# A change to a kernel

A Trainium2 kernel in raw Bass. Each change is traced through the code before it is run; then its result is given, and at the end why.

## The inputs

From the reference program:

~~~python
kernel_name = 'mk_gnn_preln_d4_gnn_r16_9cd523'
~~~

The reference program's inputs, by name, type and shape:

~~~text
x: float32 [625, 512]
src: int32 [20000]
dst: int32 [20000]
edge_weight: float32 [20000]
node_vec1: float32 [625, 1]
L0_gnn_W_conv: float32 [512, 128]
L0_gnn_b_conv: float32 [128]
L0_gnn_W_lin: float32 [128, 512]
L0_gnn_b_lin: float32 [512]
L1_gnn_W_l: float32 [512, 512]
L1_gnn_W_r: float32 [512, 512]
L1_gnn_b: float32 [512]
L2_gnn_f_w1: float32 [64, 16]
L2_gnn_f_b1: float32 [16]
L2_gnn_f_w2: float32 [16, 16]
L2_gnn_f_b2: float32 [16]
L2_gnn_s1_w: float32 [4, 16, 512]
L2_gnn_s1_b: float32 [4, 512]
L2_gnn_b1_w: float32 [4, 16, 512]
L2_gnn_b1_b: float32 [4, 512]
L2_gnn_wq: float32 [4, 512, 512]
L2_gnn_bq: float32 [4, 512]
L2_gnn_wk: float32 [4, 512, 512]
L2_gnn_bk: float32 [4, 512]
L2_gnn_wv: float32 [4, 512, 512]
L2_gnn_bv: float32 [4, 512]
L2_gnn_wo: float32 [4, 512, 512]
L2_gnn_bo: float32 [4, 512]
L2_gnn_s2_w: float32 [4, 16, 512]
L2_gnn_s2_b: float32 [4, 512]
L2_gnn_b2_w: float32 [4, 16, 512]
L2_gnn_b2_b: float32 [4, 512]
L2_gnn_m_w1: float32 [4, 512, 512]
L2_gnn_m_b1: float32 [4, 512]
L2_gnn_m_w2: float32 [4, 512, 512]
L2_gnn_m_b2: float32 [4, 512]
L3_gnn_W_f: float32 [512, 4, 64]
L3_gnn_att_src_f: float32 [4, 64]
L3_gnn_att_dst_f: float32 [4, 64]
L3_gnn_bias_f: float32 [256]
L3_gnn_W_b: float32 [512, 4, 64]
L3_gnn_att_src_b: float32 [4, 64]
L3_gnn_att_dst_b: float32 [4, 64]
L3_gnn_bias_b: float32 [256]
L3_gnn_W_fuse: float32 [512, 512]
L3_gnn_b_fuse: float32 [512]
L3_gnn_bn_gamma: float32 [512]
L3_gnn_bn_beta: float32 [512]
~~~

## The kernel

This version passes the check below. Parts that the changes do not touch are left out, as marked.

~~~python
from contextlib import ExitStack
import numpy as np
import concourse.bass as bass
from concourse import mybir
F32 = mybir.dt.float32
F32R = mybir.dt.float32r
BF16 = mybir.dt.bfloat16
F16 = mybir.dt.float16
I32 = mybir.dt.int32
ALU = mybir.AluOpType
ACT = mybir.ActivationFunctionType
AX = mybir.AxisListType
P = 128
N = 625
NT = (N + P - 1) // P
NP = NT * P
TAIL = N - (NT - 1) * P
HALF = NP // 2
D = 512
KT = D // P
E = 20000
GROUP = 512
CH = GROUP // P
NG = (E + GROUP - 1) // GROUP
ELAST = E - (NG - 1) * GROUP
WIN = 40
PASS_MUL = 2 ** 16 // WIN + 1
assert all((i * PASS_MUL) >> 16 == i // WIN for i in range(NP + 1))
HOT = 4
assert NG % HOT == 0 and NT * 2 * WIN <= 512
ACCW = NP + WIN
BLOCKS = 4
HEADS = 4
DH = D // HEADS
L3H = 4
L3C = D // (2 * L3H)
NJ = 2 * L3H
NF = 32
C16 = 16
EPS = 1e-5
NOEDGE = -1e30
RING = 6
STAGE = 2
LAG = 3
PRE_BIG = ["src", "w", "base", "dst"] + [f"l0_{t}" for t in range(NT)] + ["z1", "cond", "hall"]
MID_BIG = ["degw", "degc", "agg"] + [f"l1_{t}" for t in range(NT)]
def norm_order(ln):
    return [f"c{ln}_0", f"c{ln}_1", f"t{ln}_0", f"c{ln}_2", f"t{ln}_1", f"c{ln}_3", f"t{ln}_2",
            f"c{ln}_4", f"t{ln}_3", f"t{ln}_4"]
def attention_order(scores_first):
    steps = []
    for k in range(HEADS * NT + LAG):
        scores = [("S", k)] if k < HEADS * NT else []
        kk = k - LAG
        turned = [("PV", kk // NT - 1)] if kk >= NT and kk % NT == 0 else []
        turned += [("T", kk)] if kk >= 0 else []
        steps += scores + turned if scores_first else turned + scores
    return steps + [("PV", HEADS - 1)]
ATT = attention_order(True)
ATT_ACT = attention_order(False)
IN_HEADS = (4, 6, 8, 10)
BLOCK_BIG = (norm_order(0) + [f"q{h}" for h in range(HEADS)] + [f"k{h}" for h in range(HEADS)]
             + [f"v{t}" for t in range(NT)] + [f"{a}{b}" for a, b in ATT] + norm_order(1)
             + [f"m{o}" for o in range(KT)])
L3_BIG = ([f"l3_{t}" for t in range(NT)] + [f"mt{t}" for t in range(NT)] + ["as"]
          + [f"am{j}" for j in range(NJ)] + ["vt"]
          + ["vb0"] + sum([[f"vb{j + 1}", f"va{j}"] if j < NJ - 1 else [f"va{j}"] for j in range(NJ)], [])
          + ["rec"] + [f"rb{k}" for k in range(KT)] + [f"f{o}" for o in range(KT)])
PRE_ROW = ["vec", "brow"] + [f"o{t}" for t in range(NT)]
MID_ROW = [f"z{t}" for t in range(NT)] + sum([[f"r{t}", f"a{t}"] for t in range(NT)], [])
BLOCK_ROW = [f"wo{t}" for t in range(NT)] + [f"m2_{t}" for t in range(NT)]
L3_ROW = [f"H{t}" for t in range(NT)] + sum([[f"P{j}a", f"P{j}b"] for j in range(NJ)], []) + [f"y{t}" for t in range(NT)]
NBIG, NROW = 3, 2
ROW_SPLIT = (3 * P, NP - 3 * P)
NE = 4
assert PRE_BIG.index("hall") == len(PRE_BIG) - 1 and PRE_BIG.index("hall") % NBIG == 2
BIG0 = {n: i for i, n in enumerate(PRE_BIG + MID_BIG)}
BIGB = len(BIG0)
BIGBLK = {n: BIGB + i for i, n in enumerate(BLOCK_BIG)}
BIG3 = {n: BIGB + BLOCKS * len(BLOCK_BIG) + i for i, n in enumerate(L3_BIG)}
ROW0 = {n: i for i, n in enumerate(PRE_ROW + MID_ROW)}
ROWB = len(ROW0)
ROWBLK = {n: ROWB + i for i, n in enumerate(BLOCK_ROW)}
ROW3 = {n: ROWB + BLOCKS * len(BLOCK_ROW) + i for i, n in enumerate(L3_ROW)}
assert len(BLOCK_BIG) % NBIG == 0 and len(BLOCK_ROW) % NROW == 0
Q_CONV, Q_LIN, Q_L, Q_R = 0, 1, 2, 2 + KT
RING_BLK = 2 + 2 * KT
PERBLK = 6 * KT
F_LOADS = 3 + 2 * 4
VECS = 3 * BLOCKS * KT + 4 * KT + 1
RING_L3 = RING_BLK + BLOCKS * PERBLK
S_COND = RING_BLK
S_BLK = S_COND + 4
S_PERBLK = PERBLK + 4
S_L3 = S_BLK + BLOCKS * S_PERBLK
assert PERBLK % RING == 0 and S_PERBLK % STAGE == 0
WQ, WK, WV, WO, W1, W2 = (KT * i for i in range(6))
LN_L1, LN_IN, LN_BLK = NT, 2 * NT, 3 * NT
LN_L3 = LN_BLK + NT + BLOCKS * 2 * NT
XN_L3 = LN_BLK + BLOCKS * 2 * NT
def wide(ap640):
    return ap640.rearrange("p (h n) -> p h n", h=2)
def build(nc, a, out):
    ctx = ExitStack()
    with ctx:
        def sb(name, shape, dt):
            return ctx.enter_context(nc.sbuf_tensor(name, shape, dt))
        def sem(name):
            return ctx.enter_context(nc.semaphore(name))
# ... lines 110 to 120 left out
        bias = sb("bias", [P, 3, D], F32)
# ... lines 122 to 162 left out
        yT = arena3[:, 0:2 * KT * NP].rearrange("p (s k n) -> p s k n", s=2, k=KT)
# ... lines 164 to 167 left out
        vrow = arena2[:, :].rearrange("p (s k n) -> p s k n", s=2, k=NT)
# ... lines 169 to 181 left out
        vbuf = acc[:, 6 * NP + 2 * D:6 * NP + 4 * D].rearrange("p (b n) -> p b n", b=2)
# ... lines 183 to 198 left out
        psum = ctx.enter_context(nc.psum_tensor("psum", [P, 2 * NBIG + NROW, D], F32))
        big = [psum[:, 2 * i:2 * i + 2, :] for i in range(NBIG)]
        row = [psum[:, 2 * NBIG + i, :] for i in range(NROW)]
        den_col = psum[:, 2 * NBIG + 1, D - NT * NJ:D]
        def bwide(u):
            return big[u % NBIG][:, :, 0:HALF]
        def bflat(u):
            return big[u % NBIG][:, :, :].rearrange("p h n -> p (h n)")[:, 0:NP]
        def scat(b):
            return big[b // 2][:, b % 2, 0:NT * 2 * WIN]
        def brow(u):
            return row[u % NROW][:, :]
        big_full = sem("big_full")
        big_read = sem("big_read")
        row_full = sem("row_full")
        row_read = sem("row_read")
        raw_ld = [sem(f"raw_ld{i}") for i in range(STAGE)]
        split_done = sem("split_done")
# ... lines 217 to 224 left out
        bias_ld = sem("bias_ld")
# ... lines 226 to 251 left out
        st_up = sem("st_up")
# ... lines 253 to 262 left out
        xb_up = sem("xb_up")
# ... lines 264 to 271 left out
        vhi_up = sem("vhi_up")
        vlo_up = sem("vlo_up")
# ... lines 274 to 307 left out
        def ld_count(n):
            dmas = {S_COND + i: 5 for i in range(4)}
            for b in range(BLOCKS):
                dmas |= {S_BLK + b * S_PERBLK + PERBLK + i: 5 for i in range(4)}
            return sum(16 * dmas.get(i, 1) for i in range(n % STAGE, n + 1, STAGE))
        LD_PERBLK = ld_count(S_BLK + S_PERBLK) - ld_count(S_BLK)
        def ringpart(m):
            return ringw[:, m % RING, 0, :], ringw[:, m % RING, 1, :]
        def wait_apart(eng, semaphore, value):
            eng.wait_ge(semaphore, value)
            if not isinstance(value, int):
                eng.nop(nofuse=True)
        block = ctx.enter_context(nc.Block())
        def item_used(eng, n):
            j, st = divmod(n, NT)
            if st < NT - 1:
                eng.wait_ge(p_used, j * (NT - 1) + st + 1)
            else:
                eng.wait_ge(row_full, ROW3[f"P{j}b"] + 1)
        def pool_l3(g, rstd_of, rest):
            def item(i):
                rest(S_L3 + i, ringpart(RING_L3 + i))
# ... lines 330 to 353 left out
            def item(i):
                high(S_L3 + i, ringpart(RING_L3 + i)[0])
# ... lines 356 to 377 left out
            def rows_high(name, rows):
                act.wait_ge(big_full, BIG3[name] + 1)
                act.activation(l3rows[0:rows, 0, :], bflat(BIG3[name])[0:rows, :], ACT.Copy).then_inc(l3hi_up, 1)
            def sums(j):
                mine, other = (j % 2) * L3C, (1 - j % 2) * L3C
                act.wait_ge(row_full, ROW3[f"P{j}b"] + 1)
                if j >= 2:
                    act.wait_ge(den_full, j - 1)
                for h in range(2):
                    act.activation(den_row[h][other:other + 1], brow(ROW3[f"P{j}{'ab'[h]}"])[other:other + 1, 0:ROW_SPLIT[h]], ACT.Copy).then_inc(den_up, 1)
                for h in range(2):
                    act.activation(comb[mine:mine + L3C, j // 2, h * ROW_SPLIT[0]:h * ROW_SPLIT[0] + ROW_SPLIT[h]],
                                   brow(ROW3[f"P{j}{'ab'[h]}"])[mine:mine + L3C, 0:ROW_SPLIT[h]], ACT.Copy).then_inc(row_read, 1)
# ... lines 391 to 393 left out
            def comb_high(k):
                act.wait_ge(big_read, BIG3[f"rb{k}"] + 1)
                act.activation(combT[:, 0, k, :], comb[:, k, :], ACT.Identity, bias=l3col[:, 0, k:k + 1]).then_inc(comb_hi_up, 1)
# ... lines 397 to 419 left out
                    def weight(k):
                        return [r[:, (k % 2) * w:(k % 2 + 1) * w] for r in ringpart(RING_L3 + 2 * d + k // 2)]
# ... lines 422 to 437 left out
            def spread(u, i, n):
                free_big(pe, u)
                pick = l3pick[0:n, i:i + 1].broadcast_to([n, P])
                wide_mm(pe, u, [(pick, l3rows[0:n, part, :]) for part in range(2)]).then_inc(big_full, 1)
# ... lines 442 to 451 left out
            def den_turn(j):
                at = (1 - j % 2) * L3C
                pe.wait_ge(den_up, 2 * j + 2)
                pe.wait_ge(row_read, ROW3[f"P{j}b"] + 1)
                for t in range(NT):
                    h, c = (0, t * P) if t < 3 else (1, t * P - ROW_SPLIT[0])
                    ins = pe.matmul(den_col[:, t * NJ + j:t * NJ + j + 1], den_row[h][at:at + 1, c:c + P], ident[at:at + 1, at:at + 1],
                                    start=True, stop=True, skip_group_check=True)
                ins.then_inc(den_full, 1)
# ... lines 461 to 526 left out
            def rows_rest(name, rows, nth):
                u = BIG3[name]
                dve.wait_ge(big_read, u)
                dve.wait_ge(l3hi_up, nth)
                dve.tensor_tensor(l3rows[0:rows, 1, :], bflat(u)[0:rows, :], f32(l3rows[0:rows, 0, :]), ALU.subtract).then_inc(big_read, 1)
# ... lines 532 to 551 left out
            def comb_rest(k):
                dve.wait_ge(comb_hi_up, k + 1)
                dve.scalar_tensor_tensor(combT[:, 1, k, :], comb[:, k, :], l3col[:, 0, k:k + 1], f32(combT[:, 0, k, :]),
                                         ALU.add, ALU.subtract).then_inc(comb_lo_up, 1)
            def second_branch(j):
                u = BIG3[f"vb{j}"]
                dve.wait_ge(big_full, u + 1)
                if j >= 2:
                    dve.wait_ge(big_read, BIG3[f"va{j - 2}"] + 1)
                dve.tensor_copy(wide(vbrow[j % 2]), bwide(u)).then_inc(big_read, 1)
# ... lines 562 to 608 left out
        def finish(sp):
            for t in range(NT):
                sp.wait_ge(row_read, ROW3[f"y{t}"] + 1)
                rows = TAIL if t == NT - 1 else P
                sp.dma_start(out[t * P:t * P + rows, :], x[0:rows, t, :]).then_inc(stored, 16)
            sp.wait_ge(stored, 16 * NT)
        @block.sync
        def _(sp):
# ... lines 617 to 628 left out
            def stage(n, src, it=0):
                if n >= STAGE:
                    sp.wait_ge(split_done, n - STAGE + 1 + it * S_PERBLK)
                to = raw[:, n % STAGE, :]
                if len(src.shape) == 3:
                    to = to.rearrange("p (k c) -> p k c", k=src.shape[1])
                sp.dma_start(to, src).then_inc(raw_ld[n % STAGE], 16)
            def stage_cond(n, w, b, it=0):
                sp.wait_ge(split_done, n - STAGE + 1 + it * S_PERBLK)
                for i in range(4):
                    sp.dma_start(raw[32 * i:32 * i + C16, n % STAGE, :], w).then_inc(raw_ld[n % STAGE], 16)
                sp.dma_start(raw[C16:P:32, n % STAGE, :], b.unsqueeze(0).broadcast_to([4, D])).then_inc(raw_ld[n % STAGE], 16)
            def columns(w, h):
                return w[:, h * P:(h + 1) * P].rearrange("(k p) c -> p k c", p=P)
# ... lines 643 to 656 left out
            assert v0 == VECS
            sp.dma_start(bias[:, 0, :], a["L0_gnn_b_lin"].partition_broadcast(P)).then_inc(col_ld, 16)
            sp.dma_start(bias[:, 1, :], a["L1_gnn_b"].partition_broadcast(P)).then_inc(col_ld, 16)
            for k in range(KT):
                stage(Q_L + k, a["L1_gnn_W_l"][k * P:(k + 1) * P, :])
            for k in range(KT):
                stage(Q_R + k, a["L1_gnn_W_r"][k * P:(k + 1) * P, :])
            with sp.Fori(0, BLOCKS) as it:
                for i, (w, b) in enumerate(conds):
                    stage_cond(S_COND + i, w[it], b[it], it)
                for q in (WQ, WK, WV, WO, W1, W2):
                    for i in range(KT):
                        src = columns(by_col[q][it], i) if q in by_col else by_row[q][it][i * P:(i + 1) * P, :]
                        stage(S_BLK + q + i, src, it)
            for i, (w, b) in enumerate(conds):
                stage_cond(S_L3 - 4 + i, w[BLOCKS - 1], b[BLOCKS - 1])
            for i, w in enumerate((a["L3_gnn_W_f"], a["L3_gnn_W_b"])):
# ... lines 674 to 678 left out
        def pool_l2(g, rstd_of, rest, rest_cond):
# ... lines 680 to 687 left out
            with g.Fori(0, BLOCKS) as it:
                def rests(q, first, last):
                    for i in range(first, last):
                        rest(S_BLK + q + i, ringpart(RING_BLK + q + i), it)
                def add_bias(ln, t, b):
                    g.wait_ge(xn_up, LN_BLK + it * 2 * NT + ln * NT + t + 1)
                    g.tensor_tensor(z[:, t, :], z[:, t, :], bias[:, b, :], ALU.add).then_inc(xb_up, 1)
                rests(WQ, 2, KT)
                rests(WK, 0, 2)
                g.wait_ge(bias_ld, 48 * it + 48)
                for t in range(NT):
                    add_bias(0, t, 1)
                rests(WK, 2, KT)
                rests(WV, 0, KT)
                rests(WO, 0, 2)
                for t in range(NT):
                    g.wait_ge(vhi_up, it * NT + t + 1)
                    g.tensor_tensor(vrow[:, 1, t, :], vbuf[:, t % 2, :], vrow[:, 0, t, :].bitcast(F32), ALU.subtract).then_inc(vlo_up, 1)
                for k in range(HEADS * NT):
                    wait_apart(g, rden_up, it * HEADS * NT + k + 1)
                    g.tensor_scalar(pbuf[:, k % 4, :], pbuf[:, k % 4, :], rden[:, k:k + 1], flag[:, 1, k % NT:k % NT + 1],
                                    ALU.mult, ALU.mult).then_inc(pn_up, 1)
                    if k in IN_HEADS:
                        i = IN_HEADS.index(k)
                        rests(WO if i < 2 else W1, (i + 2) % KT, (i + 2) % KT + 1)
                for t in range(NT):
                    rstd_of(LN_BLK + it * 2 * NT + NT + t, t)
                rests(W1, 2, KT)
                for t in range(NT):
                    add_bias(1, t, 2)
                    if t in (1, 2):
# ... lines 719 to 729 left out
        def _(g):
            own = [0]
            def step(ins):
                own[0] += 1
                ins.then_inc(gstep, 1)
                g.wait_ge(gstep, own[0])
# ... lines 736 to 758 left out
            def rstd_of(i, slot):
                wait_apart(g, aggr_up, i + 1)
                g.tensor_scalar(veps[:, slot:slot + 1], mv[:, slot, 1:2], EPS, 1.0, ALU.add, ALU.mult).then_inc(eps_up, 1)
                g.wait_ge(eps_up, i + 1)
                g.tensor_tensor(rstd[:, slot:slot + 1], veps[:, slot:slot + 1], half[:, 0:1], ALU.pow).then_inc(rstd_up, 1)
            def rest(n, to, it=0):
                g.wait_ge(shi_up, n + 1 + it * S_PERBLK)
                g.tensor_tensor(to[1], raw[:, n % STAGE, :], to[0].bitcast(F32), ALU.subtract).then_inc(split_done, 1)
# ... lines 767 to 803 left out
            for t in range(NT):
                g.wait_ge(xn_up, t + 1)
                g.wait_ge(row_read, ROW0["brow"] + 1)
                g.tensor_tensor(x[:, t, :], x[:, t, :], bias[:, 0, :], ALU.add).then_inc(xb_up, 1)
            for m in range(4, RING + 1):
                rest(m, ringpart(m))
# ... lines 810 to 815 left out
        def act_l2(act, high):
            with act.Fori(0, BLOCKS) as it:
                nb, nr = it * len(BLOCK_BIG), it * len(BLOCK_ROW)
                def highs(q, first, last):
                    for i in range(first, last):
                        high(S_BLK + q + i, ringpart(RING_BLK + q + i)[0], it)
                def turned(ln, t):
                    u = BIGBLK[f"t{ln}_{t}"]
                    act.wait_ge(big_full, u + nb + 1)
                    act.activation(yT[:, 0, :, t * P:(t + 1) * P], bflat(u)[:, 0:D].rearrange("p (k n) -> p k n", k=KT),
                                   ACT.Copy).then_inc(yhi_up, 1)
                act.wait_ge(row_read, ROWB + nr)
                for i, b in enumerate(("bv", "bo", "m_b2")):
                    act.dma_start(bias[:, i, :], a["L2_gnn_" + b][it].partition_broadcast(P)).then_inc(bias_ld, 16)
                for t in range(NT):
                    if t < 4:
                        highs((WQ, WK)[t // 2], (t + 2) % KT, (t + 2) % KT + 1)
                    turned(0, t)
                for i, to in enumerate((qT, kT)):
                    for h in range(HEADS):
                        u = BIGBLK["qk"[i] + str(h)]
                        act.wait_ge(big_full, u + nb + 1)
                        act.activation(wide(to[:, 0, h, :]), bwide(u), ACT.Identity,
                                       bias=bqk[:, i, bass.ds(it * KT + h, 1)]).then_inc(qkhi_up, 1)
                        n = i * HEADS + h + 2
                        highs((WK, WV, WO)[n // KT], n % KT, n % KT + 1)
                for t in range(NT):
                    act.wait_ge(big_read, BIGBLK[f"v{t}"] + nb + 1)
                    act.activation(vrow[:, 0, t, :], vbuf[:, t % 2, :], ACT.Copy).then_inc(vhi_up, 1)
                for what, k in ATT_ACT:
                    if what == "S":
                        act.wait_ge(big_read, BIGBLK[f"S{k}"] + nb + 1)
                        act.activation(pbuf[:, k % 4, :], pbuf[:, k % 4, :], ACT.Exp, bias=nsmax[:, k:k + 1],
                                       scale=-1.0, accum_out=den[:, k:k + 1]).then_inc(exp_up, 1)
                        if k in IN_HEADS:
                            i = IN_HEADS.index(k)
                            highs(WO if i < 2 else W1, (i + 2) % KT, (i + 2) % KT + 1)
                    elif what == "T":
                        u = BIGBLK[f"T{k}"]
                        act.wait_ge(big_full, u + nb + 1)
                        act.activation(pT[:, 0, :, (k % NT) * P:(k % NT + 1) * P], bflat(u).rearrange("p (k n) -> p k n", k=NT),
                                       ACT.Copy).then_inc(phi_up, 1)
                    else:
                        u = BIGBLK[f"PV{k}"]
                        act.wait_ge(big_full, u + nb + 1)
                        act.activation(wide(qT[:, 0, k, :]), bwide(u), ACT.Copy).then_inc(ohi_up, 1)
                for t in range(NT):
                    turned(1, t)
                    if t == 2:
                        act.wait_ge(row_full, ROWBLK["wo4"] + nr + 1)
                    if t >= 2:
                        highs((W1, W1, W2)[t - 2], (2, 3, 0)[t - 2], (3, 4, 1)[t - 2])
                highs(W2, 1, 2)
                for o in range(KT):
                    act.wait_ge(big_read, BIGBLK[f"m{o}"] + nb + 1)
                    act.activation(kT[:, 0, o, :], rbuf[:, o % 2, :], ACT.Copy).then_inc(hhi_up, 1)
                    if o < 2:
                        highs(W2, 2 + o, 3 + o)
# ... lines 874 to 879 left out
        def _(act):
            def high(n, to, it=0):
                act.wait_ge(raw_ld[n % STAGE], ld_count(n) + it * LD_PERBLK)
                act.activation(to, raw[:, n % STAGE, :], ACT.Copy).then_inc(shi_up, 1)
            act.wait_ge(const1, 4)
            act.dma_start(tmp64[0][:, 0:N], a["node_vec1"].rearrange("n o -> o n").broadcast_to([2 * NF, N])).then_inc(f_ld, 16)
# ... lines 886 to 894 left out
            def turned_relu(u, i, t):
                act.wait_ge(big_full, u + 1)
                act.activation(yT[:, 0, :, t * P:(t + 1) * P], bflat(u)[:, 0:D].rearrange("p (k n) -> p k n", k=KT),
                               ACT.Relu).then_inc(yhi_up, 1)
# ... lines 899 to 951 left out
        def wide_mm(pe, u, terms):
            for i, (l, r) in enumerate(terms):
                for h in range(2):
                    ins = pe.matmul(big[u % NBIG][:, h, 0:HALF], l, r[:, h * HALF:(h + 1) * HALF],
                                    start=(i == 0), stop=(i == len(terms) - 1))
            return ins
        def row_mm(pe, to, terms):
            for i, (l, r) in enumerate(terms):
                ins = pe.matmul(to, l, r, start=(i == 0), stop=(i == len(terms) - 1))
            return ins
        def parts(l, r):
            return [(l[0], r[0]), (l[0], r[1]), (l[1], r[0])]
        def free_big(pe, u, it=0):
            if u >= NBIG:
                pe.wait_ge(big_read, u - NBIG + 1 + it)
        def free_row(pe, u, it=0):
            if u >= NROW:
                pe.wait_ge(row_read, u - NROW + 1 + it)
        def turn(pe, u, src, n):
            for k in range(n):
                ins = pe.transpose(bflat(u)[:, k * P:(k + 1) * P], src[:, k * P:(k + 1) * P], ident[:, :])
            return ins
        def wcol(m, k):
            return [w[:, k * P:(k + 1) * P] for w in ringpart(m)]
        def tile_of(t2, k, t):
            return [t2[:, s, k, t * P:(t + 1) * P] for s in range(2)]
        def both(t2, k):
            return [t2[:, s, k, :] for s in range(2)]
        def pe_l2(pe):
            pe.wait_ge(condT_up, 2)
            with pe.Fori(0, BLOCKS) as it:
                nb, nr, ns = it * len(BLOCK_BIG), it * len(BLOCK_ROW), it * S_PERBLK
                def cond(ln, t):
                    u = BIGBLK[f"c{ln}_{t}"]
                    free_big(pe, u, nb)
                    if t == 0:
                        pe.wait_ge(split_done, S_COND + 2 * ln + 2 + ns)
                    for i in range(2):
                        ins = pe.matmul(big[u % NBIG][:, i, :], condT[:, t * P:(t + 1) * P], condw[:, 2 * ln + i, :], start=True, stop=True)
                    ins.then_inc(big_full, 1)
                def turn_y(ln, t):
                    u = BIGBLK[f"t{ln}_{t}"]
                    free_big(pe, u, nb)
                    pe.wait_ge(big_read, BIGBLK[f"c{ln}_{t}"] + nb + 1)
                    turn(pe, u, ybuf[:, t % 2, :], KT).then_inc(big_full, 1)
                for n in norm_order(0):
                    (cond if n[0] == "c" else turn_y)(0, int(n[3]))
                pe.wait_ge(big_read, BIGBLK["t0_4"] + nb + 1)
                for i in range(2):
                    for h in range(HEADS):
                        u = BIGBLK["qk"[i] + str(h)]
                        free_big(pe, u, nb)
                        q = (WQ, WK)[i] + h
                        pe.wait_ge(split_done, S_BLK + q + 1 + ns)
                        wide_mm(pe, u, sum([parts(wcol(RING_BLK + q, k), both(yT, k)) for k in range(KT)], [])).then_inc(big_full, 1)
                pe.wait_ge(split_done, S_BLK + WV + KT + ns)
                for t in range(NT):
                    u = BIGBLK[f"v{t}"]
                    free_big(pe, u, nb)
                    row_mm(pe, big[u % NBIG][:, 0, :], sum([parts(tile_of(yT, k, t), ringpart(RING_BLK + WV + k)) for k in range(KT)], [])).then_inc(big_full, 1)
                for what, k in ATT:
                    u = BIGBLK[f"{what}{k}"]
                    free_big(pe, u, nb)
                    if what == "S":
                        h, t = k // NT, k % NT
                        pe.wait_ge(big_read, BIGBLK[f"k{h}"] + nb + 1)
                        wide_mm(pe, u, parts(tile_of(qT, h, t), both(kT, h))).then_inc(big_full, 1)
                    elif what == "T":
                        pe.wait_ge(pn_up, it * HEADS * NT + k + 1)
                        turn(pe, u, pbuf[:, k % 4, :], NT).then_inc(big_full, 1)
                    else:
                        pe.wait_ge(big_read, BIGBLK[f"T{k * NT + NT - 1}"] + nb + 1)
                        pe.wait_ge(vlo_up, (it + 1) * NT)
                        wide_mm(pe, u, sum([parts([vrow[:, s, st, k * DH:(k + 1) * DH] for s in range(2)], both(pT, st))
                                            for st in range(NT)], [])).then_inc(big_full, 1)
                pe.wait_ge(big_read, BIGBLK["PV3"] + nb + 1)
                pe.wait_ge(split_done, S_BLK + WO + KT + ns)
                def out_row(t):
                    u = ROWBLK[f"wo{t}"]
                    free_row(pe, u, nr)
                    row_mm(pe, brow(u)[:, :], sum([parts(tile_of(qT, h, t), ringpart(RING_BLK + WO + h)) for h in range(HEADS)], [])).then_inc(row_full, 1)
                out_row(0)
                rows = 1
                for n in norm_order(1):
# ... lines 1036 to 1038 left out
                    (cond if n[0] == "c" else turn_y)(1, int(n[3]))
                pe.wait_ge(big_read, BIGBLK["t1_4"] + nb + 1)
                for o in range(KT):
                    u = BIGBLK[f"m{o}"]
                    free_big(pe, u, nb)
                    pe.wait_ge(split_done, S_BLK + W1 + o + 1 + ns)
                    wide_mm(pe, u, sum([parts(wcol(RING_BLK + W1 + o, k), both(yT, k)) for k in range(KT)], [])).then_inc(big_full, 1)
                pe.wait_ge(hlo_up, (it + 1) * KT)
                pe.wait_ge(split_done, S_BLK + W2 + KT + ns)
                for t in range(NT):
                    u = ROWBLK[f"m2_{t}"]
                    free_row(pe, u, nr)
                    row_mm(pe, brow(u)[:, :], sum([parts(tile_of(kT, k, t), ringpart(RING_BLK + W2 + k)) for k in range(KT)], [])).then_inc(row_full, 1)
        @block.tensor
        def _(pe):
# ... lines 1054 to 1068 left out
            def turn_norm(u, i, t):
                free_big(pe, u)
                pe.wait_ge(xn_up, i + 1)
                turn(pe, u, xn[:, t % 2, :], KT).then_inc(big_full, 1)
# ... lines 1073 to 1075 left out
            pe.wait_ge(vec_ld, 16 * 9)
            pe.transpose(brow(u)[:, 0:VECS], vec[:, :], ident[0:VECS, 0:VECS]).then_inc(row_full, 1)
            u = BIG0["z1"]
            free_big(pe, u)
# ... lines 1080 to 1159 left out
        def dve_l2(dve, tile_stats, normalise, f32):
            dve.wait_ge(mask_up, NT)
            for t in range(NT):
# ... lines 1163 to 1165 left out
                dve.wait_ge(xn_up, LN_IN + t + 1)
                dve.tensor_scalar(z[:, t, :], xn[:, t % 2, :], 0.0, None, ALU.max).then_inc(z_up, 1)
                dve.wait_ge(z_up, t + 1)
                tile_stats(LN_BLK + t, NT + t, z[:, t, :])
            with dve.Fori(0, BLOCKS) as it:
                nb, nr = it * len(BLOCK_BIG), it * len(BLOCK_ROW)
                def scaled(ln, t):
                    i = LN_BLK + it * 2 * NT + ln * NT + t
                    normalise(i, i, (NT + ln * NT + t) % (2 * NT), z[:, t, :], t)
                    u = BIGBLK[f"c{ln}_{t}"]
                    dve.wait_ge(big_full, u + nb + 1)
                    dve.wait_ge(xn_up, i + 1)
                    if t >= 2:
                        dve.wait_ge(big_full, BIGBLK[f"t{ln}_{t - 2}"] + nb + 1)
                    dve.scalar_tensor_tensor(ybuf[:, t % 2, :], big[u % NBIG][:, 0, :], 1.0, xn[:, t % 2, :],
                                             ALU.add, ALU.mult).then_inc(y1_up, 1)
                    dve.wait_ge(y1_up, it * 2 * NT + ln * NT + t + 1)
                    dve.tensor_tensor(ybuf[:, t % 2, :], big[u % NBIG][:, 1, :], ybuf[:, t % 2, :], ALU.add).then_inc(big_read, 1)
                def turned_rest(ln, t):
                    u = BIGBLK[f"t{ln}_{t}"]
                    dve.wait_ge(yhi_up, 2 * NT + it * 2 * NT + ln * NT + t + 1)
                    dve.tensor_tensor(yT[:, 1, :, t * P:(t + 1) * P], bflat(u)[:, 0:D].rearrange("p (k n) -> p k n", k=KT),
                                      f32(yT[:, 0, :, t * P:(t + 1) * P]), ALU.subtract).then_inc(big_read, 1)
                def residual(name, t, xb, i, slot):
                    u = ROWBLK[f"{name}{t}"]
                    dve.wait_ge(row_full, u + nr + 1)
                    dve.wait_ge(xb_up, xb)
                    dve.tensor_tensor(z[:, t, :], brow(u)[:, :], z[:, t, :], ALU.add).then_inc(row_read, 1)
                    dve.wait_ge(row_read, u + nr + 1)
                    tile_stats(i, slot, z[:, t, :])
                for n in norm_order(0):
                    (scaled if n[0] == "c" else turned_rest)(0, int(n[3]))
                for i, to in enumerate((qT, kT)):
                    for h in range(HEADS):
                        u = BIGBLK["qk"[i] + str(h)]
                        dve.wait_ge(qkhi_up, it * 2 * HEADS + i * HEADS + h + 1)
                        dve.scalar_tensor_tensor(wide(to[:, 1, h, :]), bwide(u), bqk[:, i, bass.ds(it * KT + h, 1)],
                                                 wide(f32(to[:, 0, h, :])), ALU.add, ALU.subtract).then_inc(big_read, 1)
                for t in range(NT):
                    u = BIGBLK[f"v{t}"]
                    dve.wait_ge(bias_ld, 48 * it + 48)
                    dve.wait_ge(big_full, u + nb + 1)
                    if t >= 2:
                        dve.wait_ge(vlo_up, it * NT + t - 1)
                    dve.tensor_tensor(vbuf[:, t % 2, :], big[u % NBIG][:, 0, :], bias[:, 0, :], ALU.add).then_inc(big_read, 1)
                heads = it * HEADS * NT
                for what, k in ATT + [("last", 0)]:
                    if what == "S":
                        u = BIGBLK[f"S{k}"]
                        t = k % NT
                        if k >= 4:
                            dve.wait_ge(big_full, BIGBLK[f"T{k - 4}"] + nb + 1)
                        wait_apart(dve, big_full, u + nb + 1)
                        dve.tensor_tensor_reduce(wide(pbuf[:, k % 4, :]), bwide(u), wide(mask[:, t, :]), -DH ** -0.5, 3e38,
                                                 ALU.add, ALU.min, nsmax[:, k:k + 1]).then_inc(big_read, 1)
# ... lines 1221 to 1240 left out
                for o in range(KT + 1):
                    if o < KT:
                        u = BIGBLK[f"m{o}"]
                        dve.wait_ge(big_full, u + nb + 1)
                        if o >= 2:
                            dve.wait_ge(hlo_up, it * KT + o - 1)
                        dve.tensor_scalar(wide(rbuf[:, o % 2, :]), bwide(u), bqk[:, 2, bass.ds(it * KT + o, 1)], 0.0,
                                          ALU.add, ALU.max).then_inc(big_read, 1)
                    if o >= 1:
                        dve.wait_ge(hhi_up, it * KT + o)
                        dve.tensor_tensor(kT[:, 1, o - 1, :], rbuf[:, (o - 1) % 2, :], f32(kT[:, 0, o - 1, :]), ALU.subtract).then_inc(hlo_up, 1)
                for t in range(NT):
                    residual("m2_", t, xb + NT + t, LN_BLK + (it + 1) * 2 * NT + t, NT + t)
            for t in range(NT):
                dve.tensor_tensor(x[:, t, :], x[:, t, :], z[:, t, :], ALU.add).then_inc(x_up, 1)
        @block.vector
        def _(dve):
            own = [0]
            def step(ins):
                own[0] += 1
                ins.then_inc(dstep, 1)
                dve.wait_ge(dstep, own[0])
            def f32(ap):
                return ap.bitcast(F32)
# ... lines 1265 to 1281 left out
            step(dve.tensor_copy(base_f[:, :], bflat(u)[:, 0:NG]))
            dve.tensor_reduce(span[:, 0:1], bflat(u)[:, NG:2 * NG], AX.X, ALU.max).then_inc(big_read, 1)
            u = BIG0["dst"]
            dve.wait_ge(big_full, u + 1)
# ... lines 1286 to 1299 left out
            def tile_stats(i, slot, src):
                dve.bn_stats(stats[:, slot, :], src).then_inc(st_up, 1)
                wait_apart(dve, st_up, i + 1)
                dve.bn_aggr(mv[:, slot, :], stats[:, slot, :]).then_inc(aggr_up, 1)
            def normalise(i, ixn, slot, src, t):
                dve.wait_ge(rstd_up, i + 1)
                dve.tensor_scalar(xn[:, t % 2, :], src, mv[:, slot, 0:1], rstd[:, slot:slot + 1],
                                  ALU.subtract, ALU.mult).then_inc(xn_up, 1)
            def turned_rest(u, i, t):
                dve.wait_ge(yhi_up, i + 1)
                dve.scalar_tensor_tensor(yT[:, 1, :, t * P:(t + 1) * P], bflat(u)[:, 0:D].rearrange("p (k n) -> p k n", k=KT),
                                         0.0, f32(yT[:, 0, :, t * P:(t + 1) * P]), ALU.max, ALU.subtract).then_inc(big_read, 1)
            def relu_norm(first, slot0, names, yfirst):
                for t in range(NT + 1):
                    if t < NT:
                        if t >= 2:
                            dve.wait_ge(big_full, names[t - 2] + 1)
                        normalise(first + t, first + t, slot0 + t, x[:, t, :], t)
                    if t >= 1:
                        turned_rest(names[t - 1], yfirst + t - 1, t - 1)
# ... lines 1320 to 1327 left out
            MAGIC = 1.5 * 2.0 ** 23
            step(dve.tensor_scalar(kf, ph, float(1 / (2 * np.pi)), MAGIC, ALU.mult, ALU.add))
            step(dve.tensor_scalar(kf, kf, MAGIC, None, ALU.subtract))
            TURN_HI = 6.28125
# ... lines 1332 to 1366 left out
                def hot(g, b):
                    dve.wait_ge(scat_full, kp * NG + g + 1)
                    for j in range(CH - 1):
                        ins = dve.tensor_scalar(hot_src[b][:, j, :], iota16[:, :], src_col[:, j, bass.ds(g, 1)], None, ALU.is_equal)
                    ins.then_inc(hot_src_up, 1)
                    dve.tensor_tensor(hot_dst[:, b, :, 0:WIN], iota16[:, 0:WIN].unsqueeze(1).broadcast_to([P, CH, WIN]),
                                      dst_rel[:, :, bass.ds(g, 1)].broadcast_to([P, CH, WIN]), ALU.is_equal).then_inc(hot_dst_up, 1)
                def add(g, b):
                    w0 = dve.value_load(base_i[0:1, bass.ds(g, 1)], min_val=0, max_val=NP)
                    dve.wait_ge(scat_full, kp * NG + g + HOT + 1)
                    dve.wait_ge(scat_read, kp * NG + g + HOT)
                    win = adjacc[:, :, :, bass.ds(w0, WIN)]
                    dve.tensor_tensor(win, scat(b).rearrange("p (t c n) -> p t c n", t=NT, c=2), win, ALU.add).then_inc(scat_read, 1)
# ... lines 1380 to 1397 left out
            def own_sums(name, to):
                u = BIG0[name]
                dve.wait_ge(big_full, u + 1)
                for t in range(NT):
                    ins = dve.tensor_tensor_reduce(xn[:, t // KT, (t % KT) * P:(t % KT + 1) * P], bflat(u)[:, t * P:(t + 1) * P],
                                                   ident[:, :], 1.0, 0.0, ALU.mult, ALU.add, to[:, t:t + 1])
                ins.then_inc(big_read, 1)
                dve.wait_ge(big_read, u + 1)
# ... lines 1406 to 1466 left out
NAMES = (
# ... lines 1468 to 1475 left out
def kernel(**inputs):
# ... lines 1477 to 1482 left out
    for name in NAMES:
        v = np.ascontiguousarray(inputs[name])
        arrays["in_" + name] = v
        aps[name] = nc.dram_tensor("in_" + name, v.shape, mybir.dt.from_np(v.dtype), kind="ExternalInput").ap()
    out = nc.dram_tensor("out_x", (N, D), F32, kind="ExternalOutput").ap()
# ... lines 1488 to 1491 left out
~~~

## The check

Each version is built for the chip and then run in the instruction-level simulator with its race detector on. The run must end, and the outputs must be finite and agree with the reference within bounds. A version can fail by a data race, a semaphore race, a deadlock, NaN or inf, wrong values, a read of memory that it has not written, or a refusal by the build. The simulator fills memory that was never written with NaN and refuses most reads of bytes that still belong to an earlier tile.

## Change 1, to the kernel above

~~~diff
--- before.py
+++ after.py
@@ -42,11 +42,17 @@
 RING = 6
 STAGE = 2
 LAG = 3
+NBIG, NROW = 3, 2
 PRE_BIG = ["src", "w", "base", "dst"] + [f"l0_{t}" for t in range(NT)] + ["z1", "cond", "hall"]
 MID_BIG = ["degw", "degc", "agg"] + [f"l1_{t}" for t in range(NT)]
 def norm_order(ln):
     return [f"c{ln}_0", f"c{ln}_1", f"t{ln}_0", f"c{ln}_2", f"t{ln}_1", f"c{ln}_3", f"t{ln}_2",
             f"c{ln}_4", f"t{ln}_3", f"t{ln}_4"]
+def values_among(norm, at):
+    steps = []
+    for n in norm:
+        steps += [f"v{t}" for t in range(NT) if at[t] == n] + [n]
+    return steps + [f"v{t}" for t in range(NT) if at[t] is None]
 def attention_order(scores_first):
     steps = []
     for k in range(HEADS * NT + LAG):
@@ -58,22 +64,25 @@
     return steps + [("PV", HEADS - 1)]
 ATT = attention_order(True)
 ATT_ACT = attention_order(False)
-IN_HEADS = (4, 6, 8, 10)
+V_MADE = ("c0_3", "c0_4", "t0_4", None, None)
+V_READ = ("t0_3", "t0_4", None, None, None)
 BLOCK_BIG = (norm_order(0) + [f"q{h}" for h in range(HEADS)] + [f"k{h}" for h in range(HEADS)]
-             + [f"v{t}" for t in range(NT)] + [f"{a}{b}" for a, b in ATT] + norm_order(1)
-             + [f"m{o}" for o in range(KT)])
+             + [f"{a}{b}" for a, b in ATT] + norm_order(1) + [f"m{o}" for o in range(KT)])
 L3_BIG = ([f"l3_{t}" for t in range(NT)] + [f"mt{t}" for t in range(NT)] + ["as"]
           + [f"am{j}" for j in range(NJ)] + ["vt"]
           + ["vb0"] + sum([[f"vb{j + 1}", f"va{j}"] if j < NJ - 1 else [f"va{j}"] for j in range(NJ)], [])
           + ["rec"] + [f"rb{k}" for k in range(KT)] + [f"f{o}" for o in range(KT)])
 PRE_ROW = ["vec", "brow"] + [f"o{t}" for t in range(NT)]
 MID_ROW = [f"z{t}" for t in range(NT)] + sum([[f"r{t}", f"a{t}"] for t in range(NT)], [])
-BLOCK_ROW = [f"wo{t}" for t in range(NT)] + [f"m2_{t}" for t in range(NT)]
+ROW_SPARE = -3 * NT % NROW
+BLOCK_ROW = [f"v{t}" for t in range(NT)] + [f"spare{i}" for i in range(ROW_SPARE)] + [f"wo{t}" for t in range(NT)] + [f"m2_{t}" for t in range(NT)]
 L3_ROW = [f"H{t}" for t in range(NT)] + sum([[f"P{j}a", f"P{j}b"] for j in range(NJ)], []) + [f"y{t}" for t in range(NT)]
-NBIG, NROW = 3, 2
 ROW_SPLIT = (3 * P, NP - 3 * P)
 NE = 4
 assert PRE_BIG.index("hall") == len(PRE_BIG) - 1 and PRE_BIG.index("hall") % NBIG == 2
+BIG_SPARE = -len(BLOCK_BIG) % NBIG
+BLOCK_BIG += [f"spare{i}" for i in range(BIG_SPARE)]
+assert len(BLOCK_BIG) % NBIG == 0 and len(BLOCK_ROW) % NROW == 0
 BIG0 = {n: i for i, n in enumerate(PRE_BIG + MID_BIG)}
 BIGB = len(BIG0)
 BIGBLK = {n: BIGB + i for i, n in enumerate(BLOCK_BIG)}
@@ -82,7 +91,6 @@
 ROWB = len(ROW0)
 ROWBLK = {n: ROWB + i for i, n in enumerate(BLOCK_ROW)}
 ROW3 = {n: ROWB + BLOCKS * len(BLOCK_ROW) + i for i, n in enumerate(L3_ROW)}
-assert len(BLOCK_BIG) % NBIG == 0 and len(BLOCK_ROW) % NROW == 0
 Q_CONV, Q_LIN, Q_L, Q_R = 0, 1, 2, 2 + KT
 RING_BLK = 2 + 2 * KT
 PERBLK = 6 * KT
@@ -94,7 +102,7 @@
 S_PERBLK = PERBLK + 4
 S_L3 = S_BLK + BLOCKS * S_PERBLK
 assert PERBLK % RING == 0 and S_PERBLK % STAGE == 0
-WQ, WK, WV, WO, W1, W2 = (KT * i for i in range(6))
+WV, WQ, WK, WO, W1, W2 = (KT * i for i in range(6))
 LN_L1, LN_IN, LN_BLK = NT, 2 * NT, 3 * NT
 LN_L3 = LN_BLK + NT + BLOCKS * 2 * NT
 XN_L3 = LN_BLK + BLOCKS * 2 * NT
@@ -664,7 +672,7 @@
             with sp.Fori(0, BLOCKS) as it:
                 for i, (w, b) in enumerate(conds):
                     stage_cond(S_COND + i, w[it], b[it], it)
-                for q in (WQ, WK, WV, WO, W1, W2):
+                for q in (WV, WQ, WK, WO, W1, W2):
                     for i in range(KT):
                         src = columns(by_col[q][it], i) if q in by_col else by_row[q][it][i * P:(i + 1) * P, :]
                         stage(S_BLK + q + i, src, it)
@@ -692,24 +700,22 @@
                 def add_bias(ln, t, b):
                     g.wait_ge(xn_up, LN_BLK + it * 2 * NT + ln * NT + t + 1)
                     g.tensor_tensor(z[:, t, :], z[:, t, :], bias[:, b, :], ALU.add).then_inc(xb_up, 1)
-                rests(WQ, 2, KT)
-                rests(WK, 0, 2)
+                rests(WV, 2, KT)
+                rests(WQ, 0, 2)
                 g.wait_ge(bias_ld, 48 * it + 48)
                 for t in range(NT):
                     add_bias(0, t, 1)
-                rests(WK, 2, KT)
-                rests(WV, 0, KT)
-                rests(WO, 0, 2)
                 for t in range(NT):
                     g.wait_ge(vhi_up, it * NT + t + 1)
                     g.tensor_tensor(vrow[:, 1, t, :], vbuf[:, t % 2, :], vrow[:, 0, t, :].bitcast(F32), ALU.subtract).then_inc(vlo_up, 1)
+                rests(WQ, 2, KT)
+                rests(WK, 0, KT)
+                rests(WO, 0, KT)
+                rests(W1, 0, 2)
                 for k in range(HEADS * NT):
                     wait_apart(g, rden_up, it * HEADS * NT + k + 1)
                     g.tensor_scalar(pbuf[:, k % 4, :], pbuf[:, k % 4, :], rden[:, k:k + 1], flag[:, 1, k % NT:k % NT + 1],
                                     ALU.mult, ALU.mult).then_inc(pn_up, 1)
-                    if k in IN_HEADS:
-                        i = IN_HEADS.index(k)
-                        rests(WO if i < 2 else W1, (i + 2) % KT, (i + 2) % KT + 1)
                 for t in range(NT):
                     rstd_of(LN_BLK + it * 2 * NT + NT + t, t)
                 rests(W1, 2, KT)
@@ -827,10 +833,17 @@
                 act.wait_ge(row_read, ROWB + nr)
                 for i, b in enumerate(("bv", "bo", "m_b2")):
                     act.dma_start(bias[:, i, :], a["L2_gnn_" + b][it].partition_broadcast(P)).then_inc(bias_ld, 16)
-                for t in range(NT):
+                for n in values_among([f"t0_{t}" for t in range(NT)], V_READ):
+                    t = int(n[-1])
+                    if n[0] == "v":
+                        act.wait_ge(row_read, ROWBLK[n] + nr + 1)
+                        act.activation(vrow[:, 0, t, :], vbuf[:, t % 2, :], ACT.Copy).then_inc(vhi_up, 1)
+                        continue
                     if t < 4:
-                        highs((WQ, WK)[t // 2], (t + 2) % KT, (t + 2) % KT + 1)
+                        highs((WV, WQ)[t // 2], (t + 2) % KT, (t + 2) % KT + 1)
                     turned(0, t)
+                highs(WQ, 2, KT)
+                highs(WK, 0, 2)
                 for i, to in enumerate((qT, kT)):
                     for h in range(HEADS):
                         u = BIGBLK["qk"[i] + str(h)]
@@ -838,18 +851,12 @@
                         act.activation(wide(to[:, 0, h, :]), bwide(u), ACT.Identity,
                                        bias=bqk[:, i, bass.ds(it * KT + h, 1)]).then_inc(qkhi_up, 1)
                         n = i * HEADS + h + 2
-                        highs((WK, WV, WO)[n // KT], n % KT, n % KT + 1)
-                for t in range(NT):
-                    act.wait_ge(big_read, BIGBLK[f"v{t}"] + nb + 1)
-                    act.activation(vrow[:, 0, t, :], vbuf[:, t % 2, :], ACT.Copy).then_inc(vhi_up, 1)
+                        highs((WK, WO, W1)[n // KT], n % KT, n % KT + 1)
                 for what, k in ATT_ACT:
                     if what == "S":
                         act.wait_ge(big_read, BIGBLK[f"S{k}"] + nb + 1)
                         act.activation(pbuf[:, k % 4, :], pbuf[:, k % 4, :], ACT.Exp, bias=nsmax[:, k:k + 1],
                                        scale=-1.0, accum_out=den[:, k:k + 1]).then_inc(exp_up, 1)
-                        if k in IN_HEADS:
-                            i = IN_HEADS.index(k)
-                            highs(WO if i < 2 else W1, (i + 2) % KT, (i + 2) % KT + 1)
                     elif what == "T":
                         u = BIGBLK[f"T{k}"]
                         act.wait_ge(big_full, u + nb + 1)
@@ -994,9 +1001,19 @@
                     free_big(pe, u, nb)
                     pe.wait_ge(big_read, BIGBLK[f"c{ln}_{t}"] + nb + 1)
                     turn(pe, u, ybuf[:, t % 2, :], KT).then_inc(big_full, 1)
-                for n in norm_order(0):
-                    (cond if n[0] == "c" else turn_y)(0, int(n[3]))
-                pe.wait_ge(big_read, BIGBLK["t0_4"] + nb + 1)
+                def values(t):
+                    u = ROWBLK[f"v{t}"]
+                    free_row(pe, u, nr)
+                    pe.wait_ge(big_read, BIGBLK[f"t0_{t}"] + nb + 1)
+                    if t == 0:
+                        pe.wait_ge(split_done, S_BLK + WV + KT + ns)
+                    row_mm(pe, brow(u)[:, :], sum([parts(tile_of(yT, k, t), ringpart(RING_BLK + WV + k)) for k in range(KT)], [])).then_inc(
+                        row_full, 1 + ROW_SPARE * (t == NT - 1))
+                for n in values_among(norm_order(0), V_MADE):
+                    if n[0] == "v":
+                        values(int(n[1]))
+                    else:
+                        (cond if n[0] == "c" else turn_y)(0, int(n[3]))
                 for i in range(2):
                     for h in range(HEADS):
                         u = BIGBLK["qk"[i] + str(h)]
@@ -1004,11 +1021,6 @@
                         q = (WQ, WK)[i] + h
                         pe.wait_ge(split_done, S_BLK + q + 1 + ns)
                         wide_mm(pe, u, sum([parts(wcol(RING_BLK + q, k), both(yT, k)) for k in range(KT)], [])).then_inc(big_full, 1)
-                pe.wait_ge(split_done, S_BLK + WV + KT + ns)
-                for t in range(NT):
-                    u = BIGBLK[f"v{t}"]
-                    free_big(pe, u, nb)
-                    row_mm(pe, big[u % NBIG][:, 0, :], sum([parts(tile_of(yT, k, t), ringpart(RING_BLK + WV + k)) for k in range(KT)], [])).then_inc(big_full, 1)
                 for what, k in ATT:
                     u = BIGBLK[f"{what}{k}"]
                     free_big(pe, u, nb)
@@ -1042,7 +1054,8 @@
                     u = BIGBLK[f"m{o}"]
                     free_big(pe, u, nb)
                     pe.wait_ge(split_done, S_BLK + W1 + o + 1 + ns)
-                    wide_mm(pe, u, sum([parts(wcol(RING_BLK + W1 + o, k), both(yT, k)) for k in range(KT)], [])).then_inc(big_full, 1)
+                    wide_mm(pe, u, sum([parts(wcol(RING_BLK + W1 + o, k), both(yT, k)) for k in range(KT)], [])).then_inc(
+                        big_full, 1 + BIG_SPARE * (o == KT - 1))
                 pe.wait_ge(hlo_up, (it + 1) * KT)
                 pe.wait_ge(split_done, S_BLK + W2 + KT + ns)
                 for t in range(NT):
@@ -1193,21 +1206,25 @@
                     dve.tensor_tensor(z[:, t, :], brow(u)[:, :], z[:, t, :], ALU.add).then_inc(row_read, 1)
                     dve.wait_ge(row_read, u + nr + 1)
                     tile_stats(i, slot, z[:, t, :])
-                for n in norm_order(0):
-                    (scaled if n[0] == "c" else turned_rest)(0, int(n[3]))
+                def values(t):
+                    u = ROWBLK[f"v{t}"]
+                    dve.wait_ge(bias_ld, 48 * it + 48)
+                    dve.wait_ge(row_full, u + nr + 1)
+                    if t >= 2:
+                        dve.wait_ge(vlo_up, it * NT + t - 1)
+                    dve.tensor_tensor(vbuf[:, t % 2, :], brow(u), bias[:, 0, :], ALU.add).then_inc(
+                        row_read, 1 + ROW_SPARE * (t == NT - 1))
+                for n in values_among(norm_order(0), V_READ):
+                    if n[0] == "v":
+                        values(int(n[1]))
+                    else:
+                        (scaled if n[0] == "c" else turned_rest)(0, int(n[3]))
                 for i, to in enumerate((qT, kT)):
                     for h in range(HEADS):
                         u = BIGBLK["qk"[i] + str(h)]
                         dve.wait_ge(qkhi_up, it * 2 * HEADS + i * HEADS + h + 1)
                         dve.scalar_tensor_tensor(wide(to[:, 1, h, :]), bwide(u), bqk[:, i, bass.ds(it * KT + h, 1)],
                                                  wide(f32(to[:, 0, h, :])), ALU.add, ALU.subtract).then_inc(big_read, 1)
-                for t in range(NT):
-                    u = BIGBLK[f"v{t}"]
-                    dve.wait_ge(bias_ld, 48 * it + 48)
-                    dve.wait_ge(big_full, u + nb + 1)
-                    if t >= 2:
-                        dve.wait_ge(vlo_up, it * NT + t - 1)
-                    dve.tensor_tensor(vbuf[:, t % 2, :], big[u % NBIG][:, 0, :], bias[:, 0, :], ALU.add).then_inc(big_read, 1)
                 heads = it * HEADS * NT
                 for what, k in ATT + [("last", 0)]:
                     if what == "S":
@@ -1245,7 +1262,7 @@
                         if o >= 2:
                             dve.wait_ge(hlo_up, it * KT + o - 1)
                         dve.tensor_scalar(wide(rbuf[:, o % 2, :]), bwide(u), bqk[:, 2, bass.ds(it * KT + o, 1)], 0.0,
-                                          ALU.add, ALU.max).then_inc(big_read, 1)
+                                          ALU.add, ALU.max).then_inc(big_read, 1 + BIG_SPARE * (o == KT - 1))
                     if o >= 1:
                         dve.wait_ge(hhi_up, it * KT + o)
                         dve.tensor_tensor(kT[:, 1, o - 1, :], rbuf[:, (o - 1) % 2, :], f32(kT[:, 0, o - 1, :]), ALU.subtract).then_inc(hlo_up, 1)
~~~

### Trace

1. The hunks in order.
   - Constants: `NBIG, NROW` move up. `values_among`, `V_MADE` and `V_READ` are new and `IN_HEADS` goes. The v entries leave `BLOCK_BIG` for `BLOCK_ROW`. `ROW_SPARE` and `BIG_SPARE` pad the slot counts, and the assert moves.
   - `WV, WQ, WK` are renumbered 0, 4, 8.
   - SP stages the weights in that order.
   - Pool: `rests` and the vlo subtractions are reordered.
   - ACT: the v copies join the first turned loop, waiting on `row_read`. The highs are reordered and the in-head highs go.
   - PE: `values(t)` uses row banks inside norm 0. The old v loop and the `t0_4` wait go. The m3 increment is widened.
   - DVE: `values(t)` reads row banks, the old loop goes, and the m3 `big_read` increment is widened.

2. Slot counts. `ROW_SPARE` = -15 % 2 = 1, so `BLOCK_ROW` has 5+1+5+5 = 16 entries. `BLOCK_BIG` has 10+8+44+10+4 = 76, `BIG_SPARE` = 2, and the total is 78. The assert holds for 16 % 2 and 78 % 3. L3 bases: ROW3 starts at 22+64 = 86, even as 62 was. BIG3 moves by a multiple of 3. Bank parity in L3, `den_col` on row bank 1 included, is unchanged.

3. Do the spares keep the semaphores in step? ROWB = 22: v0..v4 = 22..26, spare 27, wo0..wo4 = 28..32, m2 = 33..37.
   - PE's v4 does `then_inc(row_full, 1 + ROW_SPARE * ...)` = 2, so `row_full` goes from 26 to 28. wo0 makes 29, which is `u + 1`.
   - DVE's v4 read takes `row_read` from 26 to 28. `free_row` for wo0 wants 27 and for wo1 wants 28. ACT's wait for v4 wants 27.
   - Trip 1, v0: it wants 21+16 = 37, the read of m2_3 (slot 36), the last user of bank 0. ACT's bias wait of 22+16 = 38 is the read of m2_4.
   - Big: m3 is index 75. Its increments of 3 take both counts from BIGB+75 to BIGB+78. In trip 1 c0_0 wants BIGB+76, met only by the m3 read, and m3 was the previous user of that bank. c0_1 wants +77 and c0_2 (index 3) wants BIGB+79, the read of c0_0. The last trip leaves BIGB+312, where BIG3 begins.
   The counts agree at every boundary.

4. Is an increment of 2 or 3 on an engine instruction legal? The Trainium skill's overview page says compute semaphores increment by 1, as against 16 for DMA. The printed passing code uses only 1 on compute instructions. `then_inc` takes a number, and the skill does not say that the build rejects a larger one. This stays open as a build risk.

5. Orders. PE: c0 c1 t0 c2 t1 v0 c3 t2 v1 c4 t3 v2 t4 v3 v4. DVE: c0 c1 t0 c2 t1 c3 t2 c4 v0 t3 v1 t4 v2 v3 v4. ACT: t0 t1 t2 v0 t3 v1 t4 v2 v3 v4. Relative big order is the same on PE and DVE, so the ordinals keep their meaning.

6. Can these wait in a ring?
   - PE v0 waits for the t0_0 read and for `split_done` through WV3. ACT makes WV2 and WV3 high before `turned(0,0)` and `turned(0,1)`, and Pool's first call is `rests(WV, 2, KT)`. Neither needs v0.
   - PE v1 wants `row_read` 22 and the t0_1 read, which DVE does before c3.
   - PE v2 wants `row_read` 23, DVE's v0 read, after DVE's c0_4. PE issued c0_4 before v2.
   - DVE t3 needs ACT's t3, which needs ACT's v0 copy (DVE v0 is earlier) and PE t3, issued before v2.
   - DVE v1 needs PE v1, earlier than c4. DVE t4 needs PE t4, which follows v2, whose needs are met.
   - DVE v2 waits `vlo_up` >= 5·it+1. Pool reaches that after WQ0 and WQ1 rests and five `xn_up` values, all produced by c0_4. ACT's WQ1 high is before its t3.
   - PE v3 wants `row_read` 24 (v1 read) and the t0_3 read. PE v4 wants 25 (v2 read) and the t0_4 read. DVE v3 and v4 want vlo of v1 and v2, already possible.
   No cycle appears.

7. Ring slots: part p is overwritten by p+6.
   - WV2, WV3, WQ0, WQ1 (2..5) replace the previous W2 0..3, behind ACT's `row_read` wait of ROWB+nr.
   - WQ2, WQ3, WK0, WK1 (6..9) replace WV0..3. ACT issues them after waiting for `row_read` of v4, so all value matmuls are complete.
   - At q0..q3, n = 2..5 gives WK2, WK3, WO0, WO1 (10..13) over WQ0..3, each after the matching `big_full`. At k0..k3, n = 6..9 gives WO2, WO3, W1_0, W1_1 over WK0..3.
   - W1_2 and W1_3 (18, 19) replace WO0 and WO1 behind the wo4 wait. W2 parts follow as before.
   No live part is overwritten.

8. Raw staging with `STAGE` 2: high(n) needs rest(n-2). ACT's WQ2 and WQ3 need rests of WQ0 and WQ1, made before the bias adds. WK0 needs rest WQ2, after Pool's vlo work. All five vhi copies precede this on ACT. At k3, W1_1 needs rest WO3, which Pool makes before the head loop. Pool's sequence runs parts 2 to 17 ascending, the same as ACT and SP. `split_done` for q_h is `S_BLK + WQ + h + 1`, with the new numbers. The head loop's first rest afterwards is W1_2, which is next. The tail lines that prepare parts 0 and 1 of the next block are left out. The old WQ numeral 0 is now WV, and whether those lines name WQ is not visible.

9. Hazards on buffers.
   - yT: PE v_t reads only token tile t, after `big_read` of t0_t, which DVE increments after `yhi_up`. Removing the `t0_4` wait before q: v4 carries that same wait and comes last, so q sees all of yT.
   - vbuf: DVE writes slot t%2 for t >= 2 after vlo of t-2, which follows vhi, so both readers are done. In the next trip, v0 follows PE's earlier `vlo_up >= (it+1)*NT` through `row_full`. ACT's read waits for `row_read` of that v. The slice begins at 6·NP+2·D of `acc`; ybuf's place is left out, and its size 2·D fits exactly below it.
   - vrow: ACT's earlier write follows PE's v_t, hence the previous PV reads. It spans all of `arena2`, and vrow must already coexist with qT, kT and pT through attention and with condw through norm 1.
   - bias slot 0 is read after `bias_ld` 48·it+48. The next load waits for all row reads of the block.
   - xn and ybuf keep their waits, and z is still added by Pool after `xn_up`.

10. PSUM: PE writes v2 to row bank 0 only after DVE's v0 read. v3 to bank 1 follows the v1 read, and wo0 (28, bank 0) follows the v4 read by count 27. Row and big banks are distinct, so no collision arises. Each `brow` tile is [128,512] fp32, one bank, and DVE's add has one PSUM input.

11. Weighing. The riskiest new access is ACT overwriting WV0's ring slot with WQ2. The `row_read` wait for v4 closes it. Second is the early vrow write, closed by `row_full` of v_t. The remaining doubts are the increments of 2 and 3 and the left-out tail loads. The forecast is a pass, with a build refusal next in likelihood.

Verdict before the run: it passes the check (chance of passing: 80 in 100).

### Result

The version passed the check.

## Why change 1 passed

A near version failed with a data race:

~~~text
RaceCondition: Single-core race (core 0)
READ(z) without proper synchronization with prior op WRITE(z) which is DVE instruction #523, but this READ is only synchronized with DVE instructions through #521.
Prior Instruction I-6049 : DVE TensorTensor wait:S[xb_up]>=R[DVE_tmp_6046] out=[dt.float32@z_set:[[2560, 128], [1, 512]]] in=[dt.float32@psum_set+3584:[[4096, 128], [1, 512]], dt.float32@z_set:[[2560, 128], [1, 512]]] op=AluOpType.add  update:S[row_read]++1
Current Instruction I-6051 : DVE BNStats wait:S[row_read]>=R[DVE_tmp_6043] out=[dt.float32@stats_set:[[60, 128], [1, 6]]] in=[dt.float32@z_set:[[2560, 128], [1, 512]]]  update:S[st_up]++1
~~~

From that version to this one:

~~~diff
--- before.py
+++ after.py
@@ -43,4 +43,5 @@
 STAGE = 2
 LAG = 3
+NBIG, NROW = 3, 2
 PRE_BIG = ["src", "w", "base", "dst"] + [f"l0_{t}" for t in range(NT)] + ["z1", "cond", "hall"]
 MID_BIG = ["degw", "degc", "agg"] + [f"l1_{t}" for t in range(NT)]
@@ -74,13 +75,13 @@
 PRE_ROW = ["vec", "brow"] + [f"o{t}" for t in range(NT)]
 MID_ROW = [f"z{t}" for t in range(NT)] + sum([[f"r{t}", f"a{t}"] for t in range(NT)], [])
-BLOCK_ROW = [f"v{t}" for t in range(NT)] + [f"wo{t}" for t in range(NT)] + [f"m2_{t}" for t in range(NT)]
+ROW_SPARE = -3 * NT % NROW
+BLOCK_ROW = [f"v{t}" for t in range(NT)] + [f"spare{i}" for i in range(ROW_SPARE)] + [f"wo{t}" for t in range(NT)] + [f"m2_{t}" for t in range(NT)]
 L3_ROW = [f"H{t}" for t in range(NT)] + sum([[f"P{j}a", f"P{j}b"] for j in range(NJ)], []) + [f"y{t}" for t in range(NT)]
-NBIG, NROW = 3, 2
 ROW_SPLIT = (3 * P, NP - 3 * P)
 NE = 4
 assert PRE_BIG.index("hall") == len(PRE_BIG) - 1 and PRE_BIG.index("hall") % NBIG == 2
-BIG_SPARE, ROW_SPARE = -len(BLOCK_BIG) % NBIG, -len(BLOCK_ROW) % NROW
+BIG_SPARE = -len(BLOCK_BIG) % NBIG
 BLOCK_BIG += [f"spare{i}" for i in range(BIG_SPARE)]
-BLOCK_ROW += [f"spare{i}" for i in range(ROW_SPARE)]
+assert len(BLOCK_BIG) % NBIG == 0 and len(BLOCK_ROW) % NROW == 0
 BIG0 = {n: i for i, n in enumerate(PRE_BIG + MID_BIG)}
 BIGB = len(BIG0)
~~~

The delicate place is where the padding slot sits in `BLOCK_ROW`. PE and DVE both make the extra increment at v4: `1 + ROW_SPARE * (t == NT - 1)`. The slot must therefore lie next to v4, before wo0. The passing list does this: v0 to v4 are 22 to 26, the spare is 27 and wo0 is 28. DVE's v4 read lifts `row_read` from 26 to 28. The wait `dve.wait_ge(row_read, u + nr + 1)` in `residual` wants 29, which only wo0's own add supplies.

The near version appended the spare at the end, so wo0 was 27 while v4 still added two. The same wait wanted 28, a count v4 had already reached, so `BNStats` could read z before the add had written it. The message names that pair: the `TensorTensor` that increments `row_read`, then `BNStats` waiting on `row_read`. The operands fit wo0: 3584 / 512 = 7 is the odd row bank, and z has no tile offset, so t = 0.

The rule comes from the code and the message: a counting wait must not be reachable before the producer's own increment. The Trainium skill agrees that a same-engine read after write on the Vector engine needs a semaphore.

The trace in hindsight. The forecast was right. Step 3 decided it: it recounted v4's jump from 26 to 28 against wo0 at 28. It did not quote `residual`'s own `row_read` wait, which wants 29 and is the wait in the near version's message, though its counts cover it. The pass settles step 4's doubt: increments of 2 and 3 on compute instructions build and simulate; on a chip, not run. Step 8 rested on left-out tail lines, and step 9 guessed at ybuf's place and at what shares `arena2`; the pass bears both out in the simulator only.

To carry over. When a padded slot is added to a counted sequence, check that it sits next to the item whose increment is widened, and recount each later wait, including the same-engine wait on an instruction's own increment.
